# Macaron block: half feed-forward, selective state-space scan, half feed-forward

A Trainium2 kernel in Tile, and a series of changes to it. Each change is traced through the code, then its result is given.

The kernel runs a half-weighted sparse feed-forward, a Mamba-style mixer and a second half feed-forward over eight batches of 512 tokens. The gate, up, input and skip projections use scaled fp16 high and low parts and three TensorE matmuls per chunk into the two-slot `gu` PSUM tag, while ScalarE and VectorE evacuate and sparsify. Python generators are interleaved by cost estimates: `fstream` for feed-forward units, `p1` for mixer projections, and `scan` for the recurrence, with `late` and `mids` queueing the output projections `wout`. DRAM tiles carry `x1d`, `x2d`, `zd`, `skd` and `bcd` between phases. The set `ready` and the slot counts in `NB` keep the code order such that a tile's slot comes free, and the scheduler derives the semaphores.

## The reference

~~~python
import numpy as np
import jax
import jax.numpy as jnp
def _softmax(x, axis=-1):
    return jax.nn.softmax(x, axis=axis)
def _gelu(x):
    return jax.nn.gelu(x, approximate=True)
def _silu(x):
    return jax.nn.silu(x)
def _sigmoid(x):
    return jax.nn.sigmoid(x)
def _layernorm(x, axis=-1, eps=1e-05):
    m = jnp.mean(x, axis=axis, keepdims=True)
    v = jnp.var(x, axis=axis, keepdims=True)
    return (x - m) / jnp.sqrt(v + eps)
def _scatter_add(tgt, idx, src, axis=0):
    return tgt.at[idx].add(src)
def _segment_sum(src, seg, n):
    return jax.ops.segment_sum(src, seg, n)
kernel_name = 'mk_macaron_d1_jaxref_r4_55c593'
def setup_inputs(seed: int=0):
    np.random.seed(seed)
    _w = jnp.asarray
    def _L0_attn_setup():
        import jax, jax.numpy as jnp
        import numpy as np
        B, L, D = (4, 512, 512)
        E, N, DT, DC = (1024, 16, 128, 4)
        EPS = 1e-05
        key = jax.random.key(seed)
        ks = jax.random.split(key, 12)
        s = lambda k, shape, scale: jax.random.normal(k, shape, jnp.float32) * scale
        return {'x': jax.random.normal(ks[0], (B, L, D), jnp.float32), 'norm_w': jnp.ones((D,), jnp.float32), 'W_skip': s(ks[1], (E, D), 0.02), 'W_in': s(ks[2], (E, D), 0.02), 'conv_w': s(ks[3], (E, 1, DC), 0.1), 'conv_b': jnp.zeros((E,), jnp.float32), 'Wd1': s(ks[4], (DT, E), 0.02), 'Wd2': s(ks[5], (E, DT), 0.02), 'bd2': jnp.zeros((E,), jnp.float32), 'WB': s(ks[6], (N, E), 0.02), 'WC': s(ks[7], (N, E), 0.02), 'A_log': s(ks[8], (E, N), 0.5), 'W_D': jnp.ones((E,), jnp.float32), 'W_out': s(ks[9], (D, E), 0.02)}
    _L0_attn_in = _L0_attn_setup()
    def _L0_ffn_setup():
        import jax, jax.numpy as jnp
        import numpy as np
        def _sparsify_2to4(h):
            B, S, I = h.shape
            g = h.reshape(B, S, I // 4, 4)
            a = jnp.abs(g)
            _, idx = jax.lax.top_k(a, 2)
            pos = jnp.arange(4)
            mask = (pos == idx[..., 0:1]) | (pos == idx[..., 1:2])
            return (g * mask.astype(g.dtype)).reshape(B, S, I)
        key = jax.random.key(seed)
        k1, k2, k3, k4 = jax.random.split(key, 4)
        B, S, H, I = (4, 512, 512, 2048)
        x = jax.random.normal(k1, (B, S, H), dtype=jnp.float32)
        w_gate = jax.random.normal(k2, (H, I), dtype=jnp.float32) / np.sqrt(H)
        w_up = jax.random.normal(k3, (H, I), dtype=jnp.float32) / np.sqrt(H)
        w_down = jax.random.normal(k4, (I, H), dtype=jnp.float32) / np.sqrt(I)
        return {'x': x, 'w_gate': w_gate, 'w_up': w_up, 'w_down': w_down}
    _L0_ffn_in = _L0_ffn_setup()
    _d = {'L0_attn_x': _L0_attn_in['x'], 'L0_attn_norm_w': _L0_attn_in['norm_w'], 'L0_attn_W_skip': _L0_attn_in['W_skip'], 'L0_attn_W_in': _L0_attn_in['W_in'], 'L0_attn_conv_w': _L0_attn_in['conv_w'], 'L0_attn_conv_b': _L0_attn_in['conv_b'], 'L0_attn_Wd1': _L0_attn_in['Wd1'], 'L0_attn_Wd2': _L0_attn_in['Wd2'], 'L0_attn_bd2': _L0_attn_in['bd2'], 'L0_attn_WB': _L0_attn_in['WB'], 'L0_attn_WC': _L0_attn_in['WC'], 'L0_attn_A_log': _L0_attn_in['A_log'], 'L0_attn_W_D': _L0_attn_in['W_D'], 'L0_attn_W_out': _L0_attn_in['W_out'], 'L0_ffn_w_gate': _L0_ffn_in['w_gate'], 'L0_ffn_w_up': _L0_ffn_in['w_up'], 'L0_ffn_w_down': _L0_ffn_in['w_down']}
    _x0 = _d['L0_attn_x']
    _d['L0_attn_x'] = jax.random.normal(jax.random.fold_in(jax.random.key(seed), 1), (8, 512, 512), dtype=_x0.dtype)
    del _x0
    return _d
def reference(L0_attn_x, L0_attn_norm_w, L0_attn_W_skip, L0_attn_W_in, L0_attn_conv_w, L0_attn_conv_b, L0_attn_Wd1, L0_attn_Wd2, L0_attn_bd2, L0_attn_WB, L0_attn_WC, L0_attn_A_log, L0_attn_W_D, L0_attn_W_out, L0_ffn_w_gate, L0_ffn_w_up, L0_ffn_w_down):
    def _L0_attn_ref(x, norm_w, W_skip, W_in, conv_w, conv_b, Wd1, Wd2, bd2, WB, WC, A_log, W_D, W_out):
        import jax, jax.numpy as jnp
        import numpy as np
        B, L, D = (4, 512, 512)
        E, N, DT, DC = (1024, 16, 128, 4)
        EPS = 1e-05
        xn = x * jax.lax.rsqrt(jnp.mean(x * x, axis=-1, keepdims=True) + EPS) * norm_w
        skip = xn @ W_skip.T
        u = xn @ W_in.T
        uc = jax.lax.conv_general_dilated(u.transpose(0, 2, 1), conv_w, (1,), [(DC - 1, 0)], dimension_numbers=('NCH', 'OIH', 'NCH'), feature_group_count=E)
        u = jax.nn.silu(uc.transpose(0, 2, 1) + conv_b)
        delta = jax.nn.softplus(u @ Wd1.T @ Wd2.T + bd2)
        Bt = u @ WB.T
        Ct = u @ WC.T
        A = -jnp.exp(A_log)
        def step(h, inps):
            d_l, b_l, c_l, u_l = inps
            h = jnp.exp(d_l[..., None] * A) * h + (d_l * u_l)[..., None] * b_l[:, None, :]
            y_l = jnp.einsum('ben,bn->be', h, c_l)
            return (h, y_l)
        h0 = jnp.zeros((x.shape[0], E, N), u.dtype)
        _, ys = jax.lax.scan(step, h0, (delta.transpose(1, 0, 2), Bt.transpose(1, 0, 2), Ct.transpose(1, 0, 2), u.transpose(1, 0, 2)))
        y = ys.transpose(1, 0, 2)
        y = (y + u * W_D) * jax.nn.silu(skip)
        return y @ W_out.T
    def _L0_ffn_ref(x, w_gate, w_up, w_down):
        import jax, jax.numpy as jnp
        import numpy as np
        def _sparsify_2to4(h):
            B, S, I = h.shape
            g = h.reshape(B, S, I // 4, 4)
            a = jnp.abs(g)
            _, idx = jax.lax.top_k(a, 2)
            pos = jnp.arange(4)
            mask = (pos == idx[..., 0:1]) | (pos == idx[..., 1:2])
            return (g * mask.astype(g.dtype)).reshape(B, S, I)
        h = jax.nn.silu(jnp.einsum('bsh,hi->bsi', x, w_gate)) * jnp.einsum('bsh,hi->bsi', x, w_up)
        h_sparse = _sparsify_2to4(h)
        return jnp.einsum('bsi,ih->bsh', h_sparse, w_down)
    x = L0_attn_x
    x = x + 0.5 * _L0_ffn_ref(_layernorm(x, axis=-1), L0_ffn_w_gate, L0_ffn_w_up, L0_ffn_w_down)
    x = x + _L0_attn_ref(_layernorm(x, axis=-1), L0_attn_norm_w, L0_attn_W_skip, L0_attn_W_in, L0_attn_conv_w, L0_attn_conv_b, L0_attn_Wd1, L0_attn_Wd2, L0_attn_bd2, L0_attn_WB, L0_attn_WC, L0_attn_A_log, L0_attn_W_D, L0_attn_W_out)
    x = x + 0.5 * _L0_ffn_ref(_layernorm(x, axis=-1), L0_ffn_w_gate, L0_ffn_w_up, L0_ffn_w_down)
    return x
_drawn_inputs = setup_inputs
def setup_inputs(seed=0):
    import zlib
    import numpy as np
    out = dict(_drawn_inputs(seed))
    spreads = {'L0_attn_norm_w': (1.0, 0.2),
     'L0_attn_conv_b': (0.0, 0.1),
     'L0_attn_bd2': (0.0, 0.1),
     'L0_attn_W_D': (1.0, 0.2)}
    factors = {}
    for name, (base, spread) in spreads.items():
        noise = np.random.default_rng([zlib.crc32(name.encode()), seed]).standard_normal(out[name].shape)
        drawn = base * np.exp(spread * noise) if base else spread * noise
        out[name] = jnp.asarray(drawn.astype(out[name].dtype))
    for name, factor in factors.items():
        out[name] = (out[name] * factor).astype(out[name].dtype)
    return out
~~~

## The kernel

This version passes the check below.

~~~python
from contextlib import ExitStack
import concourse.bass as bass
import concourse.tile as tile
from concourse import mybir
from concourse.masks import make_identity
from concourse._compat import with_exitstack
F32 = mybir.dt.float32
F16 = mybir.dt.float16
BF = mybir.dt.bfloat16
I32 = mybir.dt.int32
AF = mybir.ActivationFunctionType
ALU = mybir.AluOpType
AX = mybir.AxisListType
PSUM = bass.MemoryType.PSUM
DRAM = bass.MemoryType.DRAM
B, T, D, E, N, DT, I = 8, 512, 512, 1024, 16, 128, 2048
KD, KE, TB = D // 128, E // 128, T // 128
NQ = I // 512
GE = 4
P0F, FTAIL, PF0, PS0, PS1, HPP, WD, LAG, HPL, NSP = 1.1, 2.0, 0.37, 0.56, 0.8, 800, 4, 1, 800, 10
ORDER = [(int(c[1]), int(c[0]) - 1, "ab".index(c[2])) for c in (
    "10a 10b 11a 11b 12a 12b 13a 13b 20a 20b 14a 21a 14b 21b 15a 15b 22a 22b 16a 16b 23a 17a 17b 23b 24a 24b 25a 25b 26a 26b 27a 27b").split()]
_TC = dict(schedule_with_timeline_sim=True)
HPG, HPS, HPN = 800, 800, 800
FTAGS = set("xn xThi xTlo wt w2 sg h a cA cB cC cs xr mv bs rs nb rq".split())
NB = dict(xn=3, xT=2, wt=3, w2=2, sg=1, h=2, a=2, cA=1, cB=1, cC=1, cs=1, zT=1, wat=3, u=12, skw=2, sp=4, d=8, du=3, y=4, bt=3, hs=4, ea=5, ld=4, xr=2, wo=2)
EPS = 1e-5
XS = 2048.0
WS = 16384.0
HS = 64.0
EXPM = 0x7F800000
def merged(a, na, b, nb):
    ta = tb = 0.0
    a_live = b_live = True
    while a_live or b_live:
        if a_live and (not b_live or ta * nb <= tb * na):
            try:
                c = next(a)
                ta += c
                yield c
            except StopIteration:
                a_live = False
        else:
            try:
                c = next(b)
                tb += c
                yield c
            except StopIteration:
                b_live = False
def chain(*gens):
    for g in gens:
        yield from g
@with_exitstack
def macaron_kernel(ctx: ExitStack, tc: tile.TileContext, x, wskT, winT, nw, cw, cb,
                   wd1T, wd2T, bd2, wbcT, alog, wD, woT, wg, wu, wdn, out):
    nc = tc.nc
    V, S, G, PE = nc.vector, nc.scalar, nc.gpsimd, nc.tensor
    dram = ctx.enter_context(tc.tile_pool(name="dram", bufs=1, space=DRAM))
    ws = dram.tile([NQ * 4, 128, 3072], F16, name="ws")
    wa = dram.tile([KE, 128, 2048], F16, name="wa")
    drb = ctx.enter_context(tc.tile_pool(name="drb", bufs=2, space=DRAM))
    const = ctx.enter_context(tc.tile_pool(name="const", bufs=1))
    ident = const.tile([128, 128], F32, name="ident")
    make_identity(nc, ident)
    mhalf = const.tile([128, TB], F32, name="mhalf")
    G.memset(mhalf, -0.5)
    cws = const.tile([128, KE, 4], F32, name="cws")
    cbs = const.tile([128, KE], F32, name="cbs")
    bds = const.tile([128, KE], F32, name="bds")
    wDs = const.tile([128, KE], F32, name="wDs")
    nws = const.tile([128, KD], F32, name="nws")
    At = const.tile([128, KE, N], F32, name="At")
    sm = const.tile([128, 40], F32, name="sm")
    col = {}
    def sc(name):
        if name not in col:
            col[name] = len(col)
        c = col[name]
        return sm[:, c:c + 1]
    nc.sync.dma_start(cws, cw)
    nc.sync.dma_start(cbs, cb)
    nc.sync.dma_start(bds, bd2)
    nc.sync.dma_start(wDs, wD)
    nc.sync.dma_start(nws, nw)
    nc.sync.dma_start(At, alog)
    S.activation(At, At, AF.Exp)
    V.tensor_scalar(At, At, -1.0, None, ALU.mult)
    def floor2(dst, src):
        V.tensor_scalar(dst.bitcast(I32), src.bitcast(I32), EXPM, None, ALU.bitwise_and)
    sbF = ctx.enter_context(tc.tile_pool(name="sbF", bufs=1))
    pacc = ctx.enter_context(tc.tile_pool(name="pacc", bufs=1, space=PSUM))
    pgu = ctx.enter_context(tc.tile_pool(name="pgu", bufs=2, space=PSUM))
    ptr = ctx.enter_context(tc.tile_pool(name="ptr", bufs=2, space=PSUM))
    pools = {}
    x1d = {}
    x2d = {}
    zd = {}
    ready = set()
    att = {}
    HT = T // 2
    def buf(shape, name, dt=F32, nb=None):
        pool = sbF if name in FTAGS else pools["S"]
        return pool.tile(shape, dt, name=name, bufs=nb or NB.get(name, 2))
    def trt():
        return ptr.tile([128, 512], F32, name="trt")
    def gut():
        return pgu.tile([128, 2, T], F32, name="gu")
    def norm_T(xt, rms, hi, lo, c0):
        n = len(xt)
        mv = buf([128, n, 2], "mv")
        for i in range(n):
            bs = buf([128, 6], "bs")
            V.bn_stats(bs, xt[i])
            V.bn_aggr(mv[:, i, :], bs)
        rs = buf([128, n], "rs")
        nb = buf([128, n], "nb")
        V.tensor_scalar(rs, mv[:, :, 1], EPS, None, ALU.add)
        G.tensor_tensor(rs, rs, mhalf[:, :n], ALU.pow)
        if rms:
            q = buf([128, n], "rq")
            V.tensor_tensor(q, rs, rs, ALU.mult)
            V.tensor_tensor(q, q, mv[:, :, 1], ALU.mult)
            V.tensor_scalar(q, q, EPS, None, ALU.add)
            G.tensor_tensor(q, q, mhalf[:, :n], ALU.pow)
            V.tensor_tensor(rs, rs, q, ALU.mult)
        V.tensor_scalar(rs, rs, XS, None, ALU.mult)
        V.scalar_tensor_tensor(nb, mv[:, :, 0], -1.0, rs, ALU.mult, ALU.mult)
        pt = gut()
        for i in range(n):
            z = xt[i]
            S.activation(z, z, AF.Identity, scale=rs[:, i:i + 1], bias=nb[:, i:i + 1])
            for k in range(KD):
                PE.transpose(pt[:, i, k * 128:(k + 1) * 128], z[:, k * 128:(k + 1) * 128], ident)
        for i in range(n):
            pv = pt[:, i].rearrange("p (k t) -> p k t", k=KD)
            cs = slice(c0 + i * 128, c0 + (i + 1) * 128)
            S.activation(hi[:, :, cs], pv, AF.Copy)
            V.tensor_tensor(lo[:, :, cs], pv, hi[:, :, cs], ALU.subtract)
    def mm3(ps, whi, wlo, xhi, xlo):
        for k in range(KD):
            PE.matmul(ps, whi[:, k], xhi[:, k], start=(k == 0), stop=False)
            PE.matmul(ps, whi[:, k], xlo[:, k], start=False, stop=False)
            PE.matmul(ps, wlo[:, k], xhi[:, k], start=False, stop=(k == KD - 1))
    def rows(u, tb):
        b, second, hf = u
        t = hf * 2 + tb
        return x2d[b][t] if second else x[b, t * 128:(t + 1) * 128, :]
    def prep(u):
        xt = []
        for tb in range(2):
            t = buf([128, D], "xn")
            nc.sync.dma_start(t, rows(u, tb))
            xt.append(t)
        hi = buf([128, KD, HT], "xThi", F16, NB["xT"])
        lo = buf([128, KD, HT], "xTlo", F16, NB["xT"])
        norm_T(xt, False, hi, lo, 0)
        return hi, lo
    def sparsify(a, h):
        a16 = a.bitcast(F16).rearrange("p a t -> p (a t)").rearrange("p (a t) -> p a t", t=HT)
        cA = buf([128, 2, HT], "cA", F16)
        cB = buf([128, 2, HT], "cB", F16)
        cC = buf([128, 2, HT], "cC", F16)
        cs = buf([128, 2, HT], "cs", F16)
        V.tensor_tensor(cA, a[:, 0:2], a[:, 2:4], ALU.is_ge)
        V.tensor_tensor(cB, a[:, 0::2], a[:, 1::2], ALU.is_ge)
        V.tensor_tensor(cC[:, 0], a[:, 0], a[:, 3], ALU.is_ge)
        V.tensor_tensor(cC[:, 1], a[:, 1], a[:, 2], ALU.is_ge)
        V.tensor_tensor(cs[:, 0], cA[:, 0], cC[:, 1], ALU.add)
        V.tensor_tensor(cs[:, 1], cA[:, 1], cC[:, 0], ALU.add)
        V.tensor_tensor(cA, cA, cC, ALU.add)
        V.tensor_tensor(cA[:, 0], cA[:, 0], cB[:, 0], ALU.add)
        V.tensor_tensor(cA[:, 1], cA[:, 1], cB[:, 0], ALU.subtract)
        V.tensor_tensor(cs[:, 0], cB[:, 1], cs[:, 0], ALU.subtract)
        V.tensor_tensor(cs[:, 1], cB[:, 1], cs[:, 1], ALU.add)
        for j, (cn, op, th) in enumerate(((cA[:, 0], ALU.is_ge, 2.0), (cA[:, 1], ALU.is_ge, 1.0),
                                          (cs[:, 0], ALU.is_ge, 0.0), (cs[:, 1], ALU.is_le, 1.0))):
            V.scalar_tensor_tensor(h[:, j], cn, th, h[:, j], op, ALU.mult)
        S.activation(a16[:, :4], h, AF.Copy)
        LOENG.tensor_tensor(a16[:, 4:], h, a16[:, :4], ALU.subtract)
        return a16
    def down(u, q, a16, acc):
        for jp in range(2):
            if u == UNIT0:
                w = need(("d", q)).rearrange("p a (j d) -> p j a d", j=4)[:, 2 * jp:2 * jp + 2]
            else:
                w = buf([128, 2, 2, D], "w2", F16)
                nc.sync.dma_start(w.rearrange("p j a d -> p j (a d)"),
                                  ws[4 * q + 2 * jp:4 * q + 2 * jp + 2, :, 2048:3072].rearrange("j p c -> p j c"))
            for jj in range(2):
                j = 2 * jp + jj
                for tb in range(2):
                    ts = slice(tb * 128, (tb + 1) * 128)
                    PE.matmul(acc[tb], a16[:, j, ts], w[:, jj, 0], start=(q == 0 and j == 0), stop=False)
                    PE.matmul(acc[tb], a16[:, j, ts], w[:, jj, 1], start=False, stop=False)
                    PE.matmul(acc[tb], a16[:, 4 + j, ts], w[:, jj, 0], start=False, stop=(q == NQ - 1 and j == 3))
                yield 1.3
        if q == NQ - 1:
            evac(u, acc)
    def evac(u, acc):
        b, second, hf = u
        x1 = []
        for tb in range(2):
            t = hf * 2 + tb
            xr = buf([128, D], "xr")
            nc.sync.dma_start(xr, rows(u, tb))
            o = buf([128, D], "xn")
            V.scalar_tensor_tensor(o, acc[tb], sc("f"), xr, ALU.mult, ALU.add)
            if second:
                nc.sync.dma_start(out[b, t * 128:(t + 1) * 128, :], o)
            else:
                if t == 0:
                    x1d[b] = drb.tile([TB, 128, D], F32, name="x1d", bufs=B)
                nc.sync.dma_start(x1d[b][t], o)
            x1.append(o)
        if not second:
            mids.append(lambda: znorm(b, hf, x1))
    def znorm(b, hf, x1):
        hi = buf([128, KD, HT], "xThi", F16, NB["xT"])
        lo = buf([128, KD, HT], "xTlo", F16, NB["xT"])
        with tc.high_priority(HPN):
            norm_T(x1, True, hi, lo, 0)
        if hf == 0:
            zd[b] = drb.tile([2, 128, KD, T], F16, name="zd", bufs=B)
        nc.sync.dma_start(zd[b][0, :, :, hf * HT:(hf + 1) * HT], hi)
        nc.sync.dma_start(zd[b][1, :, :, hf * HT:(hf + 1) * HT], lo)
        ready.add(("z", b, hf))
    direct = {}
    def need(k):
        while k not in direct:
            next(fst["W"])
        return direct[k]
    def setup(st):
        ones = st.tile([128, 128], BF, name="ones")
        V.memset(ones, 1.0)
        def load(srcs):
            t = st.tile([128, 4, 2048], F32, name="wld", bufs=3)
            for k, src in enumerate(srcs):
                nc.sync.dma_start(t[:, k], src)
            return t
        def norms(w, width, nm):
            n = w.shape[-1]
            ps = [gut().rearrange("p a t -> p (a t)") for _ in range(max(width // 1024, 1))]
            for k in range(4):
                sq = st.tile([128, n], BF, name="sq", bufs=2)
                S.activation(sq, w[:, k], AF.Square)
                for c in range(n // 512):
                    o = c * 512 % width
                    PE.matmul(ps[o // 1024][:, o % 1024:o % 1024 + 512], ones, sq[:, c * 512:(c + 1) * 512],
                              start=(k == 0 and c * 512 < width), stop=(k == 3 and (c + 1) * 512 > n - width))
            m = st.tile([128, 2], F32, name="nmx", bufs=2)
            for i, pt in enumerate(ps):
                V.tensor_reduce(m[:, i:i + 1], pt[:, :min(width, 1024)], AX.X, ALU.max)
            if len(ps) > 1:
                V.tensor_tensor(m[:, :1], m[:, :1], m[:, 1:2], ALU.max)
            pw = sc("p" + nm)
            V.tensor_scalar(pw, m[:, :1], 1.02, 1e-30, ALU.mult, ALU.max)
            G.tensor_tensor(pw, pw, mhalf[:, 0:1], ALU.pow)
            floor2(pw, pw)
            V.tensor_scalar(sc("s" + nm), pw, WS, None, ALU.mult)
            inv = sc("i" + nm)
            V.reciprocal(inv, pw)
            V.tensor_scalar(inv, inv, 1.0001, None, ALU.mult)
            floor2(inv, inv)
        def split(hi, lo, w, nm):
            for k in range(w.shape[1]):
                S.activation(hi[:, k], w[:, k], AF.Copy, scale=sc("s" + nm))
                V.scalar_tensor_tensor(lo[:, k], w[:, k], sc("s" + nm), hi[:, k], ALU.mult, ALU.subtract)
        def put(w, nm, q, dst, c0, nk, nj, tag):
            t = st.tile([128, 2, 2048], F16, name="ws" + tag)
            direct[nm, q] = t
            hv, lv = (t[:, i].rearrange("p (j k m) -> p k j m", j=nj, k=nk) for i in range(2))
            split(hv, lv, w, nm)
            for i in range(2):
                nc.sync.dma_start(dst[:, :, c0 + i * 512:c0 + (i + 1) * 512].rearrange("q p c -> p q c"),
                                  t[:, i].rearrange("p (j c) -> p j c", j=nj))
        wts = [load([src[k * 128:(k + 1) * 128, :] for k in range(4)]) for src in (wg, wu)]
        wts.append(load([wdn[k * 512:(k + 1) * 512, :].rearrange("(j p) d -> p j d", p=128) for k in range(4)]))
        def gup(i, q):
            put(wts[i][:, :, q * 512:(q + 1) * 512].rearrange("p k (j m) -> p k j m", j=4),
                "gu"[i], q, ws[4 * q:4 * q + 4], i * 1024, 4, 4, "gu"[i])
        def dn(q):
            put(wts[2][:, q].rearrange("p (k j m) -> p k j m", j=4, k=1), "d", q, ws[4 * q:4 * q + 4], 2048, 1, 4, "d")
        norms(wts[0], 2048, "g")
        norms(wts[1], 2048, "u")
        V.tensor_scalar(sc("gs"), sc("ig"), 1.0 / (XS * WS), None, ALU.mult)
        V.tensor_scalar(sc("hs"), sc("pg"), HS / (XS * WS), None, ALU.mult)
        gup(0, 0)
        gup(1, 0)
        yield
        norms(wts[2], 512, "d")
        V.tensor_tensor(sc("f"), sc("ig"), sc("iu"), ALU.mult)
        V.tensor_tensor(sc("f"), sc("f"), sc("id"), ALU.mult)
        V.tensor_scalar(sc("f"), sc("f"), 0.5 / (HS * WS), None, ALU.mult)
        for q in range(1, NQ):
            dn(q - 1)
            gup(0, q)
            gup(1, q)
            yield
        dn(NQ - 1)
        yield
        wa2 = st.tile([128, 4, 2048], F32, name="wld", bufs=3)
        for i, src in enumerate((winT, wskT)):
            for k in range(KD):
                nc.sync.dma_start(wa2[:, k, i * E:(i + 1) * E], src[k * 128:(k + 1) * 128, :])
        yield
        for k in range(KD):
            V.tensor_scalar(wa2[:, k], wa2[:, k], nws[:, k:k + 1], None, ALU.mult)
            yield
        for i, nm in enumerate("wk"):
            norms(wa2[:, :, i * E:(i + 1) * E], E, nm)
            yield
            for hf in range(2):
                put(wa2[:, :, i * E + hf * 512:i * E + (hf + 1) * 512].rearrange("p k (j m) -> p k j m", j=4),
                    nm, hf, wa[4 * hf:4 * hf + 4], i * 1024, 4, 4, "gu"[hf])
                yield
        V.tensor_scalar(sc("ks"), sc("ik"), 1.0 / (XS * WS), None, ALU.mult)
        V.tensor_scalar(sc("ws"), sc("iw"), 1.0 / (XS * WS), None, ALU.mult)
        V.tensor_scalar(cws.rearrange("p e k -> p (e k)"), cws.rearrange("p e k -> p (e k)"), sc("ws"), None, ALU.mult)
    UNIT0 = (0, False, 0)
    mids, late, pend, silus = [], [], [], []
    fst = {"xT": None, "P": iter(()), "pc": 0.0}
    def can(u):
        return not u[1] or ("x2", u[0]) in ready
    def getx(u):
        with tc.high_priority(HPN):
            fst["xT"] = prep(u)
    def flush():
        while silus:
            e, su, sk, skd = silus.pop(0)
            S.activation(su, su, AF.Silu)
            if e % 2 == 1:
                S.activation(sk, sk, AF.Silu)
                nc.sync.dma_start(skd[e - 1:e + 1].rearrange("e p t -> p e t"), sk)
    def tick():
        for l in late:
            l[0] -= 1
        while late and late[0][0] <= 0:
            mids.append(late.pop(0)[1])
    def pstep():
        c = next(fst["P"], None)
        if c is not None:
            fst["pc"] -= c
        return c
    def funit(u, nxt):
        if fst["xT"] is None:
            getx(u)
        xhi, xlo = fst["xT"]
        fst["xT"] = None
        acc = [pacc.tile([128, D], F32, name=f"acc{tb}") for tb in range(2)]
        for q in range(NQ):
            a = buf([128, 4, HT], "a")
            h = buf([128, 4, HT], "h")
            sg = buf([128, 4, HT], "sg")
            for gu in range(2):
                ps = gut().rearrange("p a t -> p (a t)").rearrange("p (a t) -> p a t", t=HT)
                if u == UNIT0:
                    wt = need(("gu"[gu], q)).rearrange("p b (j k m) -> p j b k m", j=4, k=KD)
                    for j in range(4):
                        mm3(ps[:, j], wt[:, j, 0], wt[:, j, 1], xhi, xlo)
                for jp in range(2 if u != UNIT0 else 0):
                    wt = buf([128, 2, 2, KD, 128], "wt", F16)
                    nc.sync.dma_start(
                        wt.rearrange("p j b k m -> p j (b k m)"),
                        ws[4 * q + 2 * jp:4 * q + 2 * jp + 2, :, gu * 1024:(gu + 1) * 1024].rearrange("j p c -> p j c"))
                    for jj in range(2):
                        mm3(ps[:, 2 * jp + jj], wt[:, jj, 0], wt[:, jj, 1], xhi, xlo)
                with tc.high_priority(HPG):
                    if gu == 0:
                        gs = S.activation(sg, ps, AF.Silu, scale=sc("gs"))
                        with tc.issue_after(gs.ins):
                            flush()
                    else:
                        V.scalar_tensor_tensor(h, ps, sc("hs"), sg, ALU.mult, ALU.mult)
                        S.activation(a, h, AF.Abs)
                yield 5.2
            for _ in range(2 if len(mids) > 2 else 1):
                if mids:
                    mids.pop(0)()
                    yield 0.0
            if q >= 2 and fst["xT"] is None and nxt is not None and can(nxt):
                getx(nxt)
                yield 0.0
            while fst["pc"] > 0 and pstep() is not None:
                pass
            while len(pend) >= (1 if u == UNIT0 else LAG):
                yield from down(*pend.pop(0))
            with tc.high_priority(HPS):
                a16 = sparsify(a, h)
            pend.append((u, q, a16, acc))
    def fstream(units):
        for i, u in enumerate(units):
            while not can(u):
                if mids:
                    mids.pop(0)()
                    yield 0.0
                else:
                    yield None
            yield from funit(u, units[i + 1] if i + 1 < len(units) else None)
        while pend:
            yield from down(*pend.pop(0))
    def p1(b):
        while not (("z", b, 0) in ready and ("z", b, 1) in ready):
            yield None
        xhi = buf([128, KD, T], "zhi", F16, NB["zT"])
        xlo = buf([128, KD, T], "zlo", F16, NB["zT"])
        nc.sync.dma_start(xhi, zd[b][0])
        nc.sync.dma_start(xlo, zd[b][1])
        skd = drb.tile([KE, 128, T], F32, name="skd")
        us = []
        for e in range(KE):
            while len(silus) > 2 or (e == 0 and b > 1 and ("x2", b - 2) not in ready) or (e == GE and b > 0 and ("w", b - 1) not in ready):
                yield None
            ps = gut()
            if e % 2 == 0:
                sk = buf([128, 2, T], "skw")
            for c in range(2):
                wt = buf([128, 2, KD, 128], "wat", F16)
                nc.sync.dma_start(wt.rearrange("p b k m -> p (b k m)"), wa[e, :, c * 1024:(c + 1) * 1024])
                mm3(ps[:, c], wt[:, 0], wt[:, 1], xhi, xlo)
                with tc.high_priority(HPP):
                    if c == 0:
                        u = buf([128, T], "u")
                        S.activation(u, ps[:, 0], AF.Identity, scale=cws[:, e, 3:4], bias=cbs[:, e:e + 1])
                        for s in (1, 2, 3):
                            V.scalar_tensor_tensor(u[:, s:], ps[:, 0, :T - s], cws[:, e, 3 - s:4 - s], u[:, s:], ALU.mult, ALU.add)
                        us.append(u)
                    else:
                        S.activation(sk[:, e % 2], ps[:, 1], AF.Copy, scale=sc("ks"))
                yield 2.6
            silus.append((e, u, sk, skd))
        while silus:
            yield None
        pd = gut()[:, 0]
        for e in range(KE):
            w1 = buf([128, DT], "w1")
            nc.sync.dma_start(w1, wd1T[:, e])
            PE.matmul(pd, w1, us[e], start=(e == 0), stop=(e == KE - 1))
        r = buf([128, T], "r", F32, 1)
        S.activation(r, pd, AF.Copy)
        yield 7.0
        pb = gut()[:, 0]
        for e in range(KE):
            w1 = buf([128, 2 * N], "wb")
            nc.sync.dma_start(w1, wbcT[:, e])
            PE.matmul(pb[:2 * N], w1, us[e], start=(e == 0), stop=(e == KE - 1))
        bc = buf([2 * N, T], "bc", F32, 1)
        S.activation(bc, pb[:2 * N], AF.Copy)
        bcd = drb.tile([N, T], F32, name="bcd")
        nc.sync.dma_start(bcd, bc[:N])
        pc = gut()[:, 0]
        for tb in range(TB):
            PE.transpose(pc[:, tb * 2 * N:(tb + 1) * 2 * N], bc[:, tb * 128:(tb + 1) * 128], ident[:2 * N, :2 * N])
        ct = buf([128, TB, 2 * N], "ct")
        S.activation(ct.rearrange("p a n -> p (a n)"), pc[:, :TB * 2 * N], AF.Copy)
        att[b] = (us, skd, r, bcd, ct)
        yield 7.0
    def softplus(b, g):
        us, skd, r, bcd, ct = att[b]
        ds, dus = [], []
        for p in range(GE // 2):
            es = [g * GE + 2 * p + i for i in range(2)]
            exs, ws = [], []
            for e in es:
                pd = trt()
                w2 = buf([128, 128], "wdd")
                nc.sync.dma_start(w2, wd2T[:, e * 128:(e + 1) * 128])
                PE.matmul(pd, w2, r, start=True, stop=True)
                bcol = bds[:, e:e + 1]
                ex = buf([128, T], "sp")
                d = buf([128, T], "d")
                with tc.high_priority(HPL):
                    S.activation(ex, pd, AF.Abs, bias=bcol)
                    S.activation(d, pd, AF.Relu, bias=bcol)
                exs.append(ex)
                ds.append(d)
            with tc.high_priority(HPL):
                for ex in exs:
                    S.activation(ex, ex, AF.Exp, scale=-1.0)
                for ex in exs:
                    w = buf([128, T], "sp")
                    ws.append(w)
                    V.tensor_scalar(w, ex, 1.0, None, ALU.add)
                    V.scalar_tensor_tensor(ex, w, 1.0, ex, ALU.subtract, ALU.subtract)
                for w in ws:
                    S.activation(w, w, AF.Ln)
            du = buf([128, 2, T], "du")
            dus.append(du)
            for i in range(2):
                d = ds[2 * p + i]
                G.tensor_tensor(ws[i], ws[i], exs[i], ALU.subtract)
                G.tensor_tensor(d, d, ws[i], ALU.add)
                G.tensor_tensor(du[:, i], d, us[es[i]], ALU.mult)
            yield 2.0
        att[b, g] = (ds, dus)
    def scan(b):
        us, skd, r, bcd, ct = att[b]
        if (b, 0) not in att:
            yield from softplus(b, 0)
        for g in range(KE // GE):
            ds, dus = att.pop((b, g))
            y = [buf([128, GE * 128], "y") for tb in range(TB)]
            nxt = (b, g + 1) if (g + 1) * GE < KE else (b + 1, 0)
            nsp = None
            for n in range(N):
                bt = buf([128, T], "bt")
                nc.sync.dma_start(bt, bcd[n, :].unsqueeze(0).broadcast_to([128, T]))
                hs = []
                for i in range(GE):
                    e = g * GE + i
                    if i % 2 == 0:
                        h = buf([128, 2, T], "hs")
                        G.tensor_tensor(h, dus[i // 2], bt.unsqueeze(1).broadcast_to([128, 2, T]), ALU.mult)
                        hs.append(h)
                    a = buf([128, T], "ea")
                    S.activation(a, ds[i], AF.Exp, scale=At[:, e, n:n + 1])
                    V.tensor_tensor_scan(h[:, i % 2], a, h[:, i % 2], 0.0, ALU.mult, ALU.add)
                for tb in range(TB):
                    pt = trt()
                    for i in range(GE):
                        PE.transpose(pt[:, i * 128:(i + 1) * 128], hs[i // 2][:, i % 2, tb * 128:(tb + 1) * 128], ident)
                    cc = ct[:, tb, N + n:N + n + 1]
                    if n == 0:
                        S.activation(y[tb], pt, AF.Copy, scale=cc)
                    else:
                        V.scalar_tensor_tensor(y[tb], pt, cc, y[tb], ALU.mult, ALU.add)
                yield 5.1
                if nsp is None and nxt[0] in att and n >= NSP:
                    nsp = softplus(*nxt)
                for c in nsp or ():
                    yield c
                    break
            for c in nsp or ():
                yield c
            for i in range(GE):
                e = g * GE + i
                sk = buf([128, T], "ld")
                nc.sync.dma_start(sk, skd[e])
                pt = trt()
                for tb in range(TB):
                    PE.transpose(pt[:, tb * 128:(tb + 1) * 128], y[tb][:, i * 128:(i + 1) * 128], ident)
                V.scalar_tensor_tensor(us[e], us[e], wDs[:, e:e + 1], pt, ALU.mult, ALU.add)
                G.tensor_tensor(us[e], us[e], sk, ALU.mult)
                yield 0.7
            if g == 0:
                x2d[b] = drb.tile([TB, 128, D], F32, name="x2d", bufs=B)
            for th in range(2):
                late.append([WD + th, lambda b=b, g=g, th=th, us=us: wout(b, g, th, us)])
        att.pop(b)
    def wout(b, g, th, us):
        po = gut()
        for i in range(GE):
            e = g * GE + i
            wo = buf([128, D], "wo")
            nc.sync.dma_start(wo, woT[e * 128:(e + 1) * 128, :])
            for t2 in range(2):
                tb = th * 2 + t2
                PE.matmul(po[:, t2], us[e][:, tb * 128:(tb + 1) * 128], wo, start=(i == 0), stop=(i == GE - 1))
        for t2 in range(2):
            tb = th * 2 + t2
            xr = buf([128, D], "ld")
            nc.sync.dma_start(xr, x1d[b][tb] if g == 0 else x2d[b][tb])
            with tc.high_priority(HPP):
                V.tensor_tensor(xr, po[:, t2], xr, ALU.add)
            nc.sync.dma_start(x2d[b][tb], xr)
        if th == 1:
            ready.add(("w" if g == 0 else "x2", b))
    def run(g):
        for _ in g:
            pass
    LOENG = V
    UF = 62.4
    SA = 2 * (GE * 1.0 + N * 5.1 + GE * 0.7 + TB * 0.7)
    PA = 55.6
    def advance(g, budget):
        while budget > 0:
            c = next(g, None)
            if c is None:
                break
            budget -= c
        return budget
    F = fstream([(b, s == 1, h) for b, s, h in ORDER])
    fdone = 0.0
    with tc.tile_pool(name="set", bufs=1) as st:
        getx(UNIT0)
        fst["W"] = W = setup(st)
        next(W)
        while ("z", 0, 1) not in ready:
            c = next(F)
            fdone += c
            if fdone > UF * 1.1:
                next(W, None)
        for _ in W:
            pass
    pools["S"] = ctx.enter_context(tc.tile_pool(name="sbS", bufs=1))
    fst["P"] = p1(0)
    while 0 not in att:
        c = next(F)
        fst["pc"] += c * P0F
        fdone += c
    rate = (UF * len(ORDER) - fdone - FTAIL * UF) / (B * SA)
    fc = 0.0
    for i in range(B):
        fst["P"] = p1(i + 1) if i + 1 < B else iter(())
        fst["pc"] = 0.0
        done, want = 0.0, 0.0
        for c in scan(i):
            done += c
            tick()
            s = done / SA
            w = PA * (PF0 * min(s / 0.5, 1.0) if s < PS0 else PF0 + (1.0 - PF0) * (s - PS0) / (PS1 - PS0))
            fst["pc"] += w - want
            want = w
            fc = advance(F, fc + c * rate)
        while i + 1 < B and i + 1 not in att:
            tick()
            if pstep() is None:
                next(F)
    for _ in range(WD + 2):
        tick()
    run(F)
_INS = ["x", "wskT", "winT", "nw", "cw", "cb", "wd1T", "wd2T", "bd2", "wbcT", "alog", "wD", "woT", "wg", "wu", "wdn"]
def _layout(inp):
    import numpy as np
    g = lambda n: np.asarray(inp["L0_" + n])
    def col(v):
        return v.reshape(KE, 128).T
    def perm(w):
        return w.reshape(D, NQ, 128, 4).transpose(0, 1, 3, 2).reshape(D, I)
    wbc = np.concatenate([g("attn_WB"), g("attn_WC")], axis=0)
    return {
        "x": g("attn_x"),
        "wskT": g("attn_W_skip").T,
        "winT": g("attn_W_in").T,
        "nw": g("attn_norm_w").reshape(KD, 128).T,
        "cw": g("attn_conv_w").reshape(KE, 128, 4).transpose(1, 0, 2),
        "cb": col(g("attn_conv_b")),
        "wd1T": g("attn_Wd1").T.reshape(KE, 128, DT).transpose(1, 0, 2),
        "wd2T": g("attn_Wd2").T,
        "bd2": col(g("attn_bd2")),
        "wbcT": wbc.T.reshape(KE, 128, 2 * N).transpose(1, 0, 2),
        "alog": g("attn_A_log").reshape(KE, 128, N).transpose(1, 0, 2),
        "wD": col(g("attn_W_D")),
        "woT": g("attn_W_out").T,
        "wg": perm(g("ffn_w_gate")),
        "wu": perm(g("ffn_w_up")),
        "wdn": g("ffn_w_down").reshape(NQ, 128, 4, D).transpose(0, 2, 1, 3).reshape(I, D),
    }
def kernel(**inputs):
    import numpy as _np
    import concourse.bacc as _bacc
    import concourse.tile as _tile
    from concourse import mybir as _mybir
    from concourse.bass_utils import run_bass_kernel_spmd as _run
    nc = _bacc.Bacc("TRN2", target_bir_lowering=False, num_devices=1)
    laid = _layout(inputs)
    arrays, args = {}, []
    for name in _INS:
        a = _np.ascontiguousarray(laid[name])
        arrays[f"in_{name}_dram"] = a
        args.append(nc.dram_tensor(f"in_{name}_dram", a.shape, _mybir.dt.from_np(a.dtype), kind="ExternalInput").ap())
    args.append(nc.dram_tensor("out_0_dram", (B, T, D), _mybir.dt.float32, kind="ExternalOutput").ap())
    with _tile.TileContext(nc, **_TC) as tc:
        macaron_kernel(tc, *args)
    r = _run(nc, [arrays], core_ids=[0])
    return r.results[0]["out_0_dram"]
~~~

## The check

Each version is built for the chip and then run in the instruction-level simulator with its race detector on. The run must end, and the outputs must be finite and agree with the reference within bounds. A version can fail by a data race (a PSUM bank conflict among them), a semaphore race, a deadlock, NaN or inf, wrong values, a read of memory that it has not written, or a refusal by the build. The simulator fills memory that was never written with NaN and refuses most reads of bytes that still belong to an earlier tile. Tile gives a tile its slot at its first write; tiles of one tag take their slots in the order in which the code first writes them, while other ready work may be reordered; a deadlock over slots is found when the kernel is built.

## Change 1, to the kernel above

~~~diff
--- before.py
+++ after.py
@@ -17,11 +17,11 @@
 KD, KE, TB = D // 128, E // 128, T // 128
 NQ = I // 512
 GE = 4
-P0F, FTAIL, PF0, PS0, PS1, HPP, WD, LAG, HPL, NSP = 1.1, 2.0, 0.37, 0.56, 0.8, 800, 4, 1, 800, 10
+P0F, FTAIL, PF0, PS0, PS1, HPP, WD, LAG, HPL, NSP = 1.1, 1.8, 0.33, 0.52, 0.8, 2000, 6, 1, 800, 10
 ORDER = [(int(c[1]), int(c[0]) - 1, "ab".index(c[2])) for c in (
     "10a 10b 11a 11b 12a 12b 13a 13b 20a 20b 14a 21a 14b 21b 15a 15b 22a 22b 16a 16b 23a 17a 17b 23b 24a 24b 25a 25b 26a 26b 27a 27b").split()]
 _TC = dict(schedule_with_timeline_sim=True)
-HPG, HPS, HPN = 800, 800, 800
+HPG, HPS, HPN = 2000, 1, 800
 FTAGS = set("xn xThi xTlo wt w2 sg h a cA cB cC cs xr mv bs rs nb rq".split())
 NB = dict(xn=3, xT=2, wt=3, w2=2, sg=1, h=2, a=2, cA=1, cB=1, cC=1, cs=1, zT=1, wat=3, u=12, skw=2, sp=4, d=8, du=3, y=4, bt=3, hs=4, ea=5, ld=4, xr=2, wo=2)
 EPS = 1e-5
~~~

The change retunes pacing and priority constants: `FTAIL`, `PF0` and `PS0` fall, `HPP` and `HPG` rise to 2000, `WD` goes to 6 and `HPS` to 1. Two things are to be checked: whether each `wout` delayed by `WD` is traced before `p1` needs the `u` slots it releases, and whether the new priorities leave an order in which every `gu` and `a`/`h` slot is freed.

Each group end appends `[WD + th, ...]` to `late`, so the counts are 6 and 7, and every yield of `scan` calls `tick`. Group 1 yields at least 20 times, which expires group 0's entries. Group 1's own expire in the next scan or in the `i + 1 not in att` loop before it, which also ticks, and after the last batch `range(WD + 2)` gives 8 ticks for 7. `ready` gains its "w" and "x2" entries only inside `wout` at `th == 1`, when it is traced. `p1(b)` waits at `e == 0` for `("x2", b - 2)`, with 8 of 12 `u` slots live, and at `e == GE` for `("w", b - 1)`, which releases four more. So `u` is never requested ahead of its release.

Every `gut()` tile is written and last read without a yield between, except the one `ps` that `p1` keeps over `yield 2.6`: at most two live for two `gu` slots. With `LAG` = 1, `down` of `q - 1` is traced before `sparsify` of `q`, so `a` has two live tiles and `h` no more. Tiles of a tag are first written in code order, and priorities choose only among ready work. The earliest unwritten tile of these tags therefore finds a slot whose readers stand before it.

Verdict: it passes the check.

Result: the version passed the check.

## Change 2, to the kernel above

~~~diff
--- before.py
+++ after.py
@@ -408,7 +408,7 @@
         skd = drb.tile([KE, 128, T], F32, name="skd")
         us = []
         for e in range(KE):
-            while len(silus) > 2 or (e == 0 and b > 1 and ("x2", b - 2) not in ready) or (e == GE and b > 0 and ("w", b - 1) not in ready):
+            while e == GE and b > 0 and ("w", b - 1) not in ready:
                 yield None
             ps = gut()
             if e % 2 == 0:
@@ -425,11 +425,11 @@
                             V.scalar_tensor_tensor(u[:, s:], ps[:, 0, :T - s], cws[:, e, 3 - s:4 - s], u[:, s:], ALU.mult, ALU.add)
                         us.append(u)
                     else:
-                        S.activation(sk[:, e % 2], ps[:, 1], AF.Copy, scale=sc("ks"))
+                        S.activation(sk[:, e % 2], ps[:, 1], AF.Silu, scale=sc("ks"))
                 yield 2.6
-            silus.append((e, u, sk, skd))
-        while silus:
-            yield None
+            S.activation(u, u, AF.Silu)
+            if e % 2 == 1:
+                nc.sync.dma_start(skd[e - 1:e + 1].rearrange("e p t -> p e t"), sk)
         pd = gut()[:, 0]
         for e in range(KE):
             w1 = buf([128, DT], "w1")
~~~

The change applies both `Silu` activations and the `skd` store directly in `p1` instead of through `silus`, and keeps only the `("w", b - 1)` wait in the `e` loop. Two things are to be checked: whether `p1(b)` can write its first `u` tiles without blocking the `gut` slots that `wout` of batch `b - 2` needs, and whether `us` and `skd` hold finished `Silu` results before their readers run.

`fst["P"] = p1(i + 1)` starts `p1(2)` with `scan(1)`, while both `wout` calls of batch 0, group 1 sit in `late` with counts 4 and 5. The wait left in the `e` loop of `p1` acts only at `e == GE`. `w` grows by 0.37 * 55.6 / 91.2 = 0.226 per unit of `done` and a step costs 2.6, so `e` = 0 is traced in the first yields of 5.1, and `e` = 1 once `done` passes 23, at the fifth. There `funit` pops one of two `mids` entries, `th` = 0, then runs `pstep`. So `e` = 1 precedes `wout` with `th` = 1.

Those two `ps` tiles hold both `gu` slots until their activations write `u`. The twelve `u` slots hold `us[4]` to `us[7]` of batch 0 and eight tiles of batch 1. Batch 0's four are released only after `wout` with `th` = 1 reads them, and its `po = gut()` stands behind both `ps` tiles in `gu`. The circle is closed.

Both `Silu` results precede their readers in the code, and the `skd` store follows both halves of `sk`, so the values are ordered. The deadlock decides.

Verdict: it deadlocks.

Result: the version deadlocked.

~~~text
DeadlockException: Deadlock detected!
Tile w1_10846 (needed by I-10847, InstDMACopy from kernel.py::436) is waiting for a slot of tag 'w1' (without tag= or offset=, a tile's tag is its name) of pool 'sbS' (bufs=2); all of that tag's slots are held by w1_10840, w1_10843.
Tile wb_11120 (needed by I-11121, InstDMACopy from kernel.py::444) is waiting for a slot of tag 'wb' (without tag= or offset=, a tile's tag is its name) of pool 'sbS' (bufs=2); all of that tag's slots are held by wb_11114, wb_11117.
Tile u_7767 (needed by I-7768, InstActivation from kernel.py::423) is waiting for a slot of tag 'u' (without tag= or offset=, a tile's tag is its name) of pool 'sbS' (bufs=12); all of that tag's slots are held by u_2671, u_2707, u_2745, u_2944, u_4596, u_4632, u_4670, u_5060, u_6339, u_6375, u_6413, u_6449.
[cut]
~~~

## Change 3, to the kernel above

~~~diff
--- before.py
+++ after.py
@@ -5,6 +5,7 @@
 from concourse.masks import make_identity
 from concourse._compat import with_exitstack
 F32 = mybir.dt.float32
+F32R = mybir.dt.float32r
 F16 = mybir.dt.float16
 BF = mybir.dt.bfloat16
 I32 = mybir.dt.int32
@@ -16,8 +17,9 @@
 B, T, D, E, N, DT, I = 8, 512, 512, 1024, 16, 128, 2048
 KD, KE, TB = D // 128, E // 128, T // 128
 NQ = I // 512
+R = DT + 2 * N
 GE = 4
-P0F, FTAIL, PF0, PS0, PS1, HPP, WD, LAG, HPL, NSP = 1.1, 2.0, 0.37, 0.56, 0.8, 800, 4, 1, 800, 10
+P0F, FTAIL, PF0, PS0, PS1, HPP, WD, LAG, HPL, NSP = 1.1, 1.8, 0.33, 0.52, 0.8, 2000, 6, 1, 800, 10
 ORDER = [(int(c[1]), int(c[0]) - 1, "ab".index(c[2])) for c in (
     "10a 10b 11a 11b 12a 12b 13a 13b 20a 20b 14a 21a 14b 21b 15a 15b 22a 22b 16a 16b 23a 17a 17b 23b 24a 24b 25a 25b 26a 26b 27a 27b").split()]
 _TC = dict(schedule_with_timeline_sim=True)
~~~

The change adds the module constants `F32R` and `R` and retunes `FTAIL`, `PF0`, `PS0`, `HPP` and `WD` on the pacing line. Two things are to be checked: whether with `WD` at 6 every `wout` is still traced before the waits in `p1` and `fstream` depend on it, and whether `F32R` and `R` collide with no name that the kernel already uses.

`late` entries now start at 6 and 7, and `tick` runs at every yield of `scan`. Group 1 of a batch yields 16 times for `n` and 4 times for gating, so group 0's two entries reach `mids` inside the same scan. Group 1's reach it in the next scan or in the `i + 1 not in att` loop, which also ticks, and after batch 7 `range(WD + 2)` gives 8 ticks for a count of 7. `p1` yields `None` until `wout` has added `("x2", b - 2)` or `("w", b - 1)`. `fstream`, when `can(u)` is false, pops `mids` itself. Each wait thus ends only after its `wout` is traced, so the 12 `u` slots hold at most 8 tiles of one batch and 4 of another. `HPP` chooses among ready work, while tiles of one tag are still first written in code order, so the higher value changes no order of slots.

`F32R` is a new name beside `F32`, and `R` is 128 + 32 = 160. The functions use `r` in lower case, and their upper-case locals are `V`, `S`, `G`, `PE`, `HT`, `UF`, `SA`, `PA`, `F`, `W`, `LOENG` and `UNIT0`. The Trainium skill, in "DMA: Bandwidth & Descriptors", names float32r as a dtype. Both assignments stand, and no instruction changes operands through them.

Verdict: it passes the check.

Result: the version passed the check.
